# A change to a kernel

A Trainium2 kernel in raw Bass. Each change is traced through the code before it is run; then its result is given, and at the end why.

## The inputs

From the reference program:

~~~python
kernel_name = 'mk_seq_preln_d1_jaxref_r4_a7e169'
~~~

The reference program's inputs, by name, type and shape:

~~~text
L0_attn_x: float32 [4, 512, 512]
L0_attn_w_qkv: float32 [512, 1536]
L0_attn_w_out: float32 [512, 512]
L0_attn_ln_scale: float32 [32]
L0_attn_ln_bias: float32 [32]
L0_ffn_gate_weight: float32 [16, 512]
L0_ffn_expert_bias: float32 [16]
L0_ffn_gate_proj: float32 [16, 256, 512]
L0_ffn_up_proj: float32 [16, 256, 512]
L0_ffn_down_proj: float32 [16, 512, 256]
L0_ffn_shared_gate: float32 [256, 512]
L0_ffn_shared_up: float32 [256, 512]
L0_ffn_shared_down: float32 [512, 256]
~~~

## The kernel

This version passes the check below. Parts that the changes do not touch are left out, as marked.

~~~python
from contextlib import ExitStack
import numpy as np
import concourse.bass as bass
from concourse import mybir
F32 = mybir.dt.float32
F16 = mybir.dt.float16
I32 = mybir.dt.int32
ALU = mybir.AluOpType
ACT = mybir.ActivationFunctionType
AX_X = mybir.AxisListType.X
P = 128
B, N, E = 4, 512, 512
H, D = 16, 32
HG = P // D
NG = H // HG
T = B * N
MB = N // P
EC = E // P
NX, TOPK, NGR, GTOP = 16, 4, 4, 2
GSZ = NX // NGR
FF = 256
FC = FF // P
ROUTE_SCALE = 2.5
EPS = 1e-5
TB = T // P
RT = T * TOPK // P + NX
NT = TB + RT
WC = 32
XW = E + WC
XS, WS = 1024.0, 256.0
HMAX = 4096.0
NC6 = EC + FC
HC = NC6 // 2
PIECE = HC * E // 2
JB = T // P
NCOL = NX * JB
CH = NCOL // P
NEG = 1.0e30
class Tile:
    def __init__(self, r, lo):
        self.r, self.lo, self.par = r, lo, lo % 2
    def at(self, d=0):
        return self.lo + d if self.r is None else self.r * 2 + (self.lo + d)
    def plus(self, d):
        return Tile(self.r, self.lo + d)
    def uses(self, d=0):
        return self.lo // 2 + 1 + d if self.r is None else self.r + (self.lo // 2 + 1 + d)
    def is_(self, n):
        return self.r is None and self.lo == n
    def below(self, n):
        return self.r is None and self.lo < n
    def shared(self):
        return self.lo < TB
def tile_pairs(eng, lo, hi, step):
    with eng.Fori(0, (hi - lo) // 2) as r:
        step(Tile(r, lo))
        step(Tile(r, lo + 1))
def constants():
# ... lines 59 to 71 left out
    c["tie16"] = np.tile((e[None, :] < e[:, None]).reshape(1, NX * NX), (P, 1))
    g = np.arange(NGR)
    c["tie4"] = np.tile((g[None, :] < g[:, None]).reshape(1, NGR * NGR), (P, 1))
    c["iota"] = np.tile(np.arange(NCOL)[None, :], (P, 1))
# ... lines 76 to 82 left out
def build(nc, x, w_qkv, w_out, ln_scale, ln_bias, gate_w, expert_bias, w_experts, cst, out):
    ctx = ExitStack()
    with ctx:
        sb = lambda n, s, d=F32: ctx.enter_context(nc.sbuf_tensor(n, s, d))
        sem = lambda n: ctx.enter_context(nc.semaphore(n))
        x1_dram = nc.dram_tensor("x1_scratch", [TB, P, E], F32, kind="Internal").ap()
        xn_dram = nc.dram_tensor("xn_scratch", [T + P, XW], I32, kind="Internal").ap()
        w16_dram = nc.dram_tensor("w16_scratch", [(NX + 1) * P, 2, NC6, E], F16, kind="Internal").ap()
        EW = EC * 2 * FF
        arena = sb("arena", [P, (NX + 1) * EW])
        EARLY = 5
        SPLIT = 3
# ... lines 95 to 97 left out
        top = [(EARLY + SPLIT) * EW]
        def over(shape):
            n = int(np.prod(shape))
            a = arena[:, top[0]:top[0] + n]
            top[0] += n
            assert top[0] <= (NX + 1) * EW
            return a.rearrange("p (a b) -> p a b", a=shape[0]) if len(shape) == 2 else a
        gu = arena[:].bitcast(F16).rearrange("p (e h c n) -> p e h c n", e=NX + 1, h=2, c=EC)
        wqkv = over([EC, 3 * E])
        wout = over([EC, E])
        xnT = over([EC, N])
        qT = over([NG, N])
        kT = over([NG, N])
        s_sq = over([HG, N])
        xres = over([MB, E])
        C = {k: sb("c_" + k, [P, v.shape[1]]) for k, v in cst.items()}
        ident = C["ident"][:]
        ident16 = sb("ident16", [P, P], F16)
        ln_s, ln_b = sb("ln_s", [P, 1]), sb("ln_b", [P, 1])
# ... lines 117 to 131 left out
        sa = lambda n, s, d=F32: att.enter_context(nc.sbuf_tensor(n, s, d))
        xin = sa("xin", [P, MB, E])
        vtok = sa("vtok", [P, MB, E])
        qkn = sa("qkn", [P, 2 * E])
        s_p4 = sa("s_p4", [P, 2, HG, N])
        t1, t2 = s_sq[:, 0:2, :].rearrange("p j n -> p (j n)"), s_sq[:, 2:4, :].rearrange("p j n -> p (j n)")
        xn2 = s_p4[:, 0]
        x2T = s_p4[:, 1, 0:2, :].rearrange("p j (c n) -> p j c n", c=EC)
        ra = sa("ra", [P, MB * TOPK, P], F16)
        rb = sa("rb", [P, MB * TOPK, NCOL], F16)
        cmp = rb[:].rearrange("p i n -> p (i n)").bitcast(F32)
# ... lines 143 to 159 left out
        sm = lambda n, s, d=F32: moe.enter_context(nc.sbuf_tensor(n, s, d))
# ... lines 161 to 174 left out
        bank = [ctx.enter_context(nc.psum_tensor(f"bank{i}", [P, 512], F32)) for i in range(8)]
        quad = lambda bk: bk[:].rearrange("p (c n) -> p c n", c=4)
# ... lines 177 to 184 left out
        var1, std1, xn_ready = sem("var1"), sem("std1"), sem("xn_ready")
        xT_ps, xT_sb, qkv_ps = sem("xT_ps"), sem("xT_sb"), sem("qkv_ps")
        rope_parts, centred, squares, hvar, hstd, qkn_ready = map(sem, (
            "rope_parts", "centred", "squares", "hvar", "hstd", "qkn_ready"))
        v_sb, qkT_ps, qkT_sb = sem("v_sb"), sem("qkT_ps"), sem("qkT_sb")
        scores_ps, sq_done, p4_done, p4_masked, pv_done, att_done = map(sem, (
            "scores_ps", "sq_done", "p4_done", "p4_masked", "pv_done", "att_done"))
        proj_ps, x1_ready, var2, std2, xn2_ready = map(sem, ("proj_ps", "x1_ready", "var2", "std2", "xn2_ready"))
        x2T_ps, x2T_sb, logits_ps, scores_sig, sel_ready, pos_ps, ab_ready, tab_ps = map(sem, (
            "x2T_ps", "x2T_sb", "logits_ps", "scores_sig", "sel_ready", "pos_ps", "ab_ready", "tab_ps"))
# ... lines 195 to 208 left out
        NCST = len(cst) + 6
        block = ctx.enter_context(nc.Block())
        FIRST = 9
        def all_tiles(eng, step, routing):
            for t in range(FIRST):
                step(Tile(None, t))
                routing(t)
            tile_pairs(eng, FIRST, TB - 1, step)
            for t in range(TB - 1, TB + 3):
                step(Tile(None, t))
            tile_pairs(eng, TB + 3, NT - 1, step)
            step(Tile(None, NT - 1))
        @block.sync
        def _(sp):
            sp.dma_start(xin[:], x[0]).then_inc(xin_in, 16)
            for k, v in cst.items():
                sp.dma_start(C[k][:], v).then_inc(consts_in, 16)
# ... lines 226 to 239 left out
            def load_half(n):
                if n >= 2:
                    sp.wait_ge(lo_done, 2 * (n - 1))
                e, j = divmod(n, 2)
                sp.dma_start(stage[:, j], w_experts[e][:, j]).then_inc(stage_in[j], 16)
            def store_half(n):
                sp.wait_ge(lo_done, 2 * (n + 1))
                e, j = divmod(n, 2)
                sp.dma_start(w16_dram[e * P:e * P + P, :, HC * j:HC * j + HC, :].rearrange("p h c n -> p h (c n)"),
                             halves[:, j]).then_inc(halves_out[j], 16)
            def load_expert(e):
                sp.dma_start(gu[:, bass.ds(e, 1)].rearrange("p a h c n -> p (a h) (c n)"),
                             w16_dram[bass.ds(e * P, P), :, 0:EC, :].rearrange("p h c n -> p h (c n)")
                             ).then_inc(experts_in, 16)
            def store_weights(b):
                sp.wait_ge(weights_ready, b + 1)
                sp.dma_start(xn_dram[N * b:N * b + N, E:XW].rearrange("(m p) e -> p m e", p=P),
                             wrow[:].bitcast(I32)).then_inc(weights_out, 16)
            NH = 2 * (NX + 1)
# ... lines 259 to 281 left out
            def load_rows(t):
                k = t.par
                if not t.below(2):
                    sp.wait_ge(gT_ps, t.at(-1))
                sp.dma_start(xg[:, k, 0:E], xn_dram[bass.ds(t.at() * P, P), 0:E]).then_inc(rows_in[k], 16)
            def load_residual(t):
                sp.dma_start(x1r[:, t.par], x1_dram[bass.ds(t.at(), 1)].rearrange("m p e -> p (m e)")
                             ).then_inc(x1r_in[t.par], 16)
            def store_result(t):
                sp.wait_ge(y_sb, t.at(1))
                sp.dma_start(out[bass.ds(t.at() * P, P), :], yy[:, t.par]).then_inc(fin_out[t.par], 16)
            def load_down(t):
                k = t.par
                if not t.below(2):
                    sp.wait_ge(y_ps, t.at(-1))
                e = 0 if t.shared() else sp.value_load(expert_id[0:1, bass.ds(t.at(-TB), 1)], min_val=0, max_val=NX)
                sp.dma_start(wd[:, k].rearrange("p h c n -> p h (c n)"),
                             w16_dram[bass.ds(e * P, P), :, EC:NC6, :].rearrange("p h c n -> p h (c n)")
                             ).then_inc(wd_in[k], 16)
            def shared_step(t):
                if t.r is not None or t.lo < TB - 2:
                    load_rows(t.plus(2))
                if not t.below(3):
                    store_result(t.plus(-3))
                    load_residual(t.plus(-1))
            def shared_and_expert(t):
                shared_step(t)
                load_expert(t.at(EARLY - 1))
            sp.wait_ge(proj_ps, MB * B)
            sp.wait_ge(x1_out, 16 * B)
            sp.wait_ge(xn2_out, 16 * B)
            for t in range(2):
                load_rows(Tile(None, t))
# ... lines 315 to 321 left out
            LATE = NX + 1 - EARLY
# ... lines 323 to 335 left out
        def _(pe):
            pe.wait_ge(consts_in, 16 * NCST)
            pe.wait_ge(memset_done, 1)
            def transposed_rows(b, src, ready, m, done, copied):
                pe.wait_ge(ready, b * MB + (m + 1))
                if m >= 2:
                    pe.wait_ge(copied, b * MB + (m - 1))
                for c in range(EC):
                    mm = pe.transpose(quad(bank[4 + m % 2])[:, c], src[:, m, c * P:c * P + P], ident)
                mm.then_inc(done, 1)
            def qkv(b, m):
                pe.wait_ge(xT_sb, b * MB + (m + 1))
                for w in range(3):
                    if m:
                        pe.wait_ge(*((rope_parts, b * MB + m) if w < 2 else (v_sb, b * MB + m)))
                    for c in range(EC):
                        mm = pe.matmul(bank[w][:], xnT[:, c, m * P:m * P + P], wqkv[:, c, w * E:w * E + E],
                                       start=(c == 0), stop=(c == EC - 1))
                    mm.then_inc(qkv_ps, 1)
            def qk_transposes(b, m):
                pe.wait_ge(qkn_ready, b * MB + (m + 1))
                if m:
                    pe.wait_ge(qkT_sb, b * (2 * MB) + 2 * m)
                for w in range(2):
                    for g in range(NG):
                        mm = pe.transpose(quad(bank[6 + w])[:, g], qkn[:, w * E + g * P:w * E + g * P + P], ident)
                    mm.then_inc(qkT_ps, 1)
            def logits(b, m):
                pe.wait_ge(x2T_sb, b * MB + (m + 1))
                for c in range(EC):
                    mm = pe.matmul(bank[3][:, m * NX:m * NX + NX], x2T[:, m % 2, c, :], gwT[:, c, :],
                                   start=(c == 0), stop=(c == EC - 1))
                if m == MB - 1:
                    mm.then_inc(logits_ps, 1)
            def places(b, bk=bank[4]):
                pe.wait_ge(sel_ready, b + 1)
                for m in range(MB):
                    o = bk[:, m * NX:m * NX + NX]
                    pe.matmul(o, C["before"][:], sel[:, m, :], start=True, stop=False)
                    mm = pe.matmul(o, ones[:], seen[:, m, :], start=False, stop=True)
                mm.then_inc(pos_ps, 1)
            def table(b, bk=bank[5]):
                pe.wait_ge(ab_ready, b + 1)
                for h in range(CH):
                    for i in range(MB * TOPK):
                        mm = pe.matmul(bk[:, h * P:h * P + P], rb[:, i, h * P:h * P + P], ra[:, i, :],
                                       start=(i == 0), stop=(i == MB * TOPK - 1))
                mm.then_inc(tab_ps, 1)
            def sequence(b, before):
                if before is not None:
                    pe.wait_ge(x1_ready, before * MB + 1)
                for m in range(MB):
                    transposed_rows(b, xin, xn_ready, m, xT_ps, xT_sb)
                if before is not None:
                    pe.wait_ge(x1_ready, b * MB)
                pe.wait_ge(wqkv_in, 16)
                for m in range(MB):
                    qkv(b, m)
                    if m:
                        qk_transposes(b, m - 1)
                if before is not None:
                    for m in range(MB):
                        transposed_rows(before, xn2, xn2_ready, m, x2T_ps, x2T_sb)
                        if m:
                            logits(before, m - 1)
                    logits(before, MB - 1)
                qk_transposes(b, MB - 1)
                pe.wait_ge(qkT_sb, b * (2 * MB) + 2 * MB)
                pe.wait_ge(v_sb, b * MB + MB)
                for i in range(NG * MB + 1):
                    if i == 0 and before is not None:
                        pe.wait_ge(scores_sig, b)
                    if i < NG * MB:
                        g, kb = divmod(i, MB)
                        for j in range(HG):
                            if i:
                                pe.wait_ge(sq_done, b * (NG * MB * HG) + (HG * (i - 1) + j + 1))
                            r = slice(D * j, D * j + D)
                            pe.matmul(bank[j][:, 0:N - P * kb], kT[r, g, P * kb:P * kb + P], qT[r, g, P * kb:N],
                                      start=True, stop=True).then_inc(scores_ps, 1)
                    if i:
                        g, kb = divmod(i - 1, MB)
                        if kb == 0 and g:
                            pe.wait_ge(att_done, b * NG + g)
                        for j in range(HG):
                            pe.wait_ge(p4_masked, b * (NG * MB * HG) + (HG * (i - 1) + j + 1))
                            r = slice(D * j, D * j + D)
                            p4 = s_p4[:, (i - 1) % 2, j, 0:N - P * kb]
                            pe.matmul(bank[6][r, P * kb:N], vtok[:, kb, (g * HG + j) * D:(g * HG + j) * D + D], p4,
                                      start=(kb == 0), stop=(kb == MB - 1), skip_group_check=True)
                            mm = pe.matmul(bank[7][r, P * kb:N], ones[:, 0:D], p4,
                                           start=(kb == 0), stop=(kb == MB - 1), skip_group_check=True)
                        mm.then_inc(pv_done, 1)
                    if before is not None:
                        if i == 7:
                            places(before)
                        if i == 15:
                            table(before)
                pe.wait_ge(wout_in, 16)
                pe.wait_ge(att_done, b * NG + NG)
                for m in range(MB):
                    for g in range(NG):
                        mm = pe.matmul(bank[m][:], attT[:, g, m * P:m * P + P], wout[:, g, :],
                                       start=(g == 0), stop=(g == NG - 1))
                    mm.then_inc(proj_ps, 1)
            sequence(0, None)
            with pe.Fori(0, B - 1) as r:
                sequence(r + 1, r)
            for m in range(MB):
                transposed_rows(B - 1, xn2, xn2_ready, m, x2T_ps, x2T_sb)
                if m:
                    logits(B - 1, m - 1)
            logits(B - 1, MB - 1)
            def gather_T(t):
                k = t.par
                if t.shared():
                    pe.wait_ge(rows_in[k], t.uses() * 16)
                else:
                    pe.wait_ge(xg_in[k], t.plus(-TB).uses() * 16)
                if not t.below(2):
                    pe.wait_ge(gT_sb, t.at(-1))
                for c in range(2 * EC):
                    mm = pe.transpose(oct16(bank[k])[:, c], xg[:, k, 0:E].bitcast(F16)[:, c * P:c * P + P], ident16[:])
                mm.then_inc(gT_ps, 1)
            def gate_up(t, e, chunks):
                k = t.par
                for c in chunks:
                    for xh, wh in ((0, 0), (0, 1), (1, 0)):
                        w = gu[:, 0, wh, c, :] if e is None else gu[:, bass.ds(e, 1), wh, c, :]
                        mm = pe.matmul(bank[2 + k][:], xgT[:, k, xh * EC + c, :], w,
                                       start=(c == 0 and xh + wh == 0), stop=(c == EC - 1 and xh == 1))
                return mm
            def hidden_T(t):
                k = t.par
                pe.wait_ge(h_ready, t.at(1))
                if not t.below(1):
                    pe.wait_ge(hT_sb, t.at())
                for c in range(2 * FC):
                    mm = pe.transpose(oct16(bank[4])[:, c], h16[:, k, c // FC, (c % FC) * P:(c % FC) * P + P], ident16[:])
                mm.then_inc(hT_ps, 1)
            def down(t):
                k = t.par
                pe.wait_ge(hT_sb, t.at(1))
                pe.wait_ge(wd_in[k], 16 if t.shared() else t.plus(-TB).uses(1) * 16)
                if not t.below(2):
                    pe.wait_ge(y_sb, t.at(-1))
                for c in range(FC):
                    for hh_, wh in ((0, 0), (0, 1), (1, 0)):
                        mm = pe.matmul(bank[5 + k][:], hT[:, k, hh_ * FC + c, :], wd[:, k, wh, c, :],
                                       start=(c == 0 and hh_ + wh == 0), stop=(c == FC - 1 and hh_ == 1))
                mm.then_inc(y_ps, 1)
# ... lines 487 to 501 left out
            def routing(t):
# ... lines 503 to 506 left out
                elif t == 6:
                    pe.wait_ge(sel_ready, B + 1)
                    pe.matmul(bank[7][:, 0:NX], ones[:], seen[:, 0, :], start=True, stop=True).then_inc(count_ps, 1)
                elif t == 7:
                    pe.wait_ge(tiles_known, 1)
                    for h in range(CH):
                        pe.matmul(bank[7][:, 0:RT], slot_tab[:, h, :], tile_hot[:, h, :], start=(h == 0), stop=(h == CH - 1))
                    for h in range(CH):
                        mm = pe.matmul(bank[7][:, RT:2 * RT], C["col_id"][:, h * P:h * P + P], tile_hot[:, h, :],
                                       start=(h == 0), stop=(h == CH - 1))
                    mm.then_inc(ids_ps, 1)
                    pe.wait_ge(ids_ready, 1)
            pe.wait_ge(experts_in, 16 * EARLY)
# ... lines 520 to 524 left out
        def _(act):
            act.wait_ge(consts_in, 16 * NCST)
            act.wait_ge(memset_done, 1)
            def split_hi(j, q):
                a = slice(q * PIECE, q * PIECE + PIECE)
                act.activation(halves[:, j, 0, a], stage[:, j, a], ACT.Copy, scale=WS).then_inc(hi_done, 1)
            def split_next(b, i):
                j, q = i // 2 % 2, i % 2
                if q == 0:
                    act.wait_ge(stage_in[j], b * (16 * MB) + 16 * (i // 4 + 1))
                    if i >= 4 or not isinstance(b, int):
                        act.wait_ge(halves_out[j], b * (16 * MB) + 16 * (i // 4))
                split_hi(j, q)
            def copy_rows(b, m):
                act.wait_ge(x2T_ps, b * MB + (m + 1))
                act.activation(x2T[:, m % 2], quad(bank[4 + m % 2]), ACT.Copy).then_inc(x2T_sb, 1)
            def gate_scores(b):
                act.wait_ge(logits_ps, b + 1)
                act.activation(sc[:].rearrange("p m e -> p (m e)"), bank[3][:, 0:MB * NX], ACT.Sigmoid).then_inc(scores_sig, 1)
            def qkT(b, m):
                for w, dst in enumerate((qT, kT)):
                    act.wait_ge(qkT_ps, b * (2 * MB) + (2 * m + w + 1))
                    act.activation(dst[:, :, m * P:m * P + P], quad(bank[6 + w]), ACT.Identity,
                                   bias=ln_b[:, 0:1], scale=ln_s[:, 0:1]).then_inc(qkT_sb, 1)
            def deviation(n):
                act.wait_ge(var1, n)
                act.activation(sd[:], mv[:, :, 1], ACT.Sqrt, bias=eps[:, 0:1]).then_inc(std1, 1)
            def sequence(b, before):
                for m in range(MB):
                    act.wait_ge(xT_ps, b * MB + (m + 1))
                    act.activation(xnT[:, :, m * P:m * P + P], quad(bank[4 + m % 2]), ACT.Copy).then_inc(xT_sb, 1)
                for m in range(MB):
                    act.wait_ge(qkv_ps, b * (3 * MB) + (3 * m + 3))
                    if m == 0 and before is not None:
                        act.wait_ge(xn2_out, b * 16)
                    act.activation(vtok[:, m, :], bank[2][:], ACT.Copy).then_inc(v_sb, 1)
                    act.wait_ge(centred, b * MB + (m + 1))
                    act.activation(t2[:], t1[:], ACT.Square).then_inc(squares, 1)
                    act.wait_ge(hvar, b * MB + (m + 1))
                    act.activation(hs[:, 1, :], hs[:, 0, :], ACT.Sqrt, bias=eps[:, 0:1], scale=1.0 / D).then_inc(hstd, 1)
                    if m:
                        qkT(b, m - 1)
                if before is not None:
                    for m in range(MB):
                        copy_rows(before, m)
                    gate_scores(before)
                qkT(b, MB - 1)
                for i in range(NG * MB):
                    kb = i % MB
                    for j in range(HG):
                        n = HG * i + j
                        act.wait_ge(scores_ps, b * (NG * MB * HG) + (n + 1))
                        if i:
                            act.wait_ge(p4_done, b * (NG * MB * HG) + (n - HG + 1))
                        act.activation(s_sq[:, j, 0:N - P * kb], bank[j][:, 0:N - P * kb], ACT.Square).then_inc(sq_done, 1)
                    split_next(b, i)
                    if i == 13:
                        deviation(b + 2)
                act.wait_ge(var2, b + 1)
                act.activation(sd[:], mv[:, :, 1], ACT.Sqrt, bias=eps[:, 0:1]).then_inc(std2, 1)
                for m in range(MB):
                    act.wait_ge(xn2_ready, b * MB + (m + 1))
                    act.activation(xn16[:, m, 0, :], xn2[:, m, :], ACT.Copy, scale=XS).then_inc(xhi_done, 1)
            deviation(1)
            sequence(0, None)
            with act.Fori(0, B - 1) as r:
                sequence(r + 1, r)
            for m in range(MB):
# ... lines 593 to 596 left out
            def copy_hidden(t):
                k = t.par
                act.wait_ge(hT_ps, t.at(1))
                if not t.below(2):
                    act.wait_ge(y_ps, t.at(-1))
                act.activation(hT[:, k], oct16(bank[4])[:, 0:2 * FC], ACT.Copy).then_inc(hT_sb, 1)
            def copy_T(t):
                k = t.par
                act.wait_ge(gT_ps, t.at(1))
                if not t.below(2):
                    act.wait_ge(gu_ps, t.at(-1))
                act.activation(xgT[:, k], oct16(bank[k]), ACT.Copy).then_inc(gT_sb, 1)
            def step(t):
                k = t.par
                if not t.is_(NT - 1):
                    copy_T(t.plus(1))
                if not t.is_(0):
                    copy_hidden(t.plus(-1))
                act.wait_ge(gu_ps, t.at(1))
                if not t.below(2):
                    act.wait_ge(up_used, t.at(-1))
                act.activation(sg[:, k], bank[2 + k][:, 0:FF], ACT.Silu, scale=1.0 / (XS * WS)).then_inc(silu_done, 1)
            copy_T(Tile(None, 0))
            all_tiles(act, step, lambda t: None)
            copy_hidden(Tile(None, NT - 1))
        @block.gpsimd
        def _(pool):
# ... lines 624 to 631 left out
            pool.wait_ge(consts_in, 16 * NCST)
            def sequence(b):
                for n in range(NG * MB * HG):
                    pool.wait_ge(p4_done, b * (NG * MB * HG) + (n + 1))
                    d = s_p4[:, (n // HG) % 2, n % HG, 0:P]
                    pool.tensor_tensor(d, d, C["causal"][:], ALU.mult).then_inc(p4_masked, 1)
            sequence(0)
            with pool.Fori(0, B - 1) as r:
                sequence(r + 1)
            def weight(t):
                k = t.par
                pool.wait_ge(gT_ps, t.at(1))
                pool.wait_ge(h_ready, t.at(-1))
                e = pool.value_load(expert_id[0:1, bass.ds(t.at(-TB), 1)], min_val=0, max_val=NX)
                pool.tensor_copy(wr[:, k:k + 1], xg[:, k, E:XW].bitcast(F32)[:, bass.ds(e, 1)]
                                 ).then_inc(weights_here, 1)
            def gather_numbers(t, again=False):
                if not t.below(TB + 2):
                    pool.wait_ge(xg_in[t.par], t.plus(-TB).uses(0 if again else -1) * 16)
                pool.tensor_copy(gidx[:, t.par:t.par + 1], row_id[:, bass.ds(t.at(-TB), 1)]).then_inc(numbers, 1)
            def scatter_numbers(t):
                pool.tensor_copy(sidx[:, t.par:t.par + 1], row_id[:, bass.ds(t.at(-TB), 1)]).then_inc(numbers, 1)
            def gather(t):
                k = t.par
                pool.indirect_dma_start(out=xg[:, k], out_offset=None, in_=xn_dram,
                                        in_offset=bass.IndirectOffsetOnAxis(ap=gidx[:, k:k + 1], axis=0)
                                        ).then_inc(xg_in[k], 16)
            def scatter(t):
                k = t.par
                pool.indirect_dma_start(out=out, out_offset=bass.IndirectOffsetOnAxis(ap=sidx[:, k:k + 1], axis=0),
                                        in_=yy[:, k], in_offset=None, compute_op=ALU.add).then_inc(added, 16)
            def weight_and_rows(t):
                weight(t.plus(-2))
                pool.wait_ge(weights_here, t.at(-1 - TB))
                pool.wait_ge(numbers, t.at(-1 - TB) * 2 if not t.below(TB + 4) else t.at(2 - TB))
                if t.is_(NT - 1):
                    gather_numbers(t.plus(-1), again=True)
                else:
                    gather_numbers(t.plus(1))
                gather(t)
            def step(t):
                weight_and_rows(t)
                pool.wait_ge(y_sb, t.at(-3))
                pool.wait_ge(added, t.at(-4 - TB) * 16)
                scatter_numbers(t.plus(-3))
                scatter(t.plus(-4))
# ... lines 678 to 718 left out
        def _(dve):
# ... lines 720 to 723 left out
            def norm_stats(m, src, last):
                dve.bn_stats(st[:, m, :], src[:, m, :])
                if last is not None:
                    dve.drain()
                    for k in range(MB):
                        i = dve.bn_aggr(mv[:, k, :], st[:, k, :])
                    i.then_inc(last, 1)
            def normed(dst, src, ready):
                dve.reciprocal(sd[:], sd[:])
                dve.drain()
                for m in range(MB):
                    dve.tensor_scalar(dst[:, m, :], src[:, m, :], mv[:, m, 0:1], sd[:, m:m + 1],
                                      ALU.subtract, ALU.mult).then_inc(ready, 1)
            def split_lo(j, q):
                a = slice(q * PIECE, q * PIECE + PIECE)
                dve.scalar_tensor_tensor(out=halves[:, j, 1, a], in0=stage[:, j, a], scalar=WS, in1=halves[:, j, 0, a],
                                         op0=ALU.mult, op1=ALU.subtract).then_inc(lo_done, 1)
            dve.tensor_copy(ident16[:], C["ident16"][:]).then_inc(chain, 1)
            fl = lambda a: a.rearrange("p m e -> p (m e)")
            n1, n2 = MB * NGR, MB * NGR * 2
            oh = oh4[:].rearrange("p (m k e) -> p m k e", m=MB, k=TOPK)
            row = lambda a: a.unsqueeze(2).to_broadcast([P, MB, TOPK, NX])
            member = lambda a: a.unsqueeze(2).to_broadcast([P, n1, GSZ])
            groups = lambda a: fl(a).rearrange("p (g s) -> p g s", s=GSZ)
            def compare(val, n):
                q = "p (m e f) -> p m e f"
                c1 = cmp1[:, 0:MB * n * n].rearrange(q, m=MB, e=n)
                c2 = cmp2[:, 0:MB * n * n].rearrange(q, m=MB, e=n)
                f = val.unsqueeze(2).to_broadcast([P, MB, n, n])
                e = val.unsqueeze(3).to_broadcast([P, MB, n, n])
                dve.tensor_tensor(c1, f, e, ALU.is_gt)
                dve.tensor_tensor(c2, f, e, ALU.is_equal)
                dve.drain()
            def ranks(dst, n, tie):
                q = "p (m e f) -> p m e f"
                c1 = cmp1[:, 0:MB * n * n].rearrange(q, m=MB, e=n)
                c2 = cmp2[:, 0:MB * n * n].rearrange(q, m=MB, e=n)
                dve.tensor_tensor(c2, c2, tie.rearrange("p (e f) -> p e f", e=n).unsqueeze(1).to_broadcast(
                    [P, MB, n, n]), ALU.mult)
                dve.drain()
                dve.tensor_tensor(c1, c1, c2, ALU.add)
                dve.drain()
                dve.tensor_reduce(dst, c1, AX_X, ALU.add)
                dve.drain()
            def group_sums(b):
                dve.tensor_copy(tok4[:], C["token"][:, bass.ds(b * MB, MB)])
                dve.wait_ge(scores_sig, b + 1)
                dve.tensor_tensor(bi[:], sc[:], ebias[:].unsqueeze(1).to_broadcast([P, MB, NX]), ALU.add)
                dve.drain()
# ... lines 773 to 786 left out
            def group_choice():
                gs = gp[:, 6, 0:n1].rearrange("p (m g) -> p m g", m=MB)
                compare(gs, NGR)
                ranks(gp[:, 7, 0:n1].rearrange("p (m g) -> p m g", m=MB), NGR, C["tie4"][:])
                dve.tensor_scalar(gp[:, 5, 0:n1], gp[:, 7, 0:n1], float(GTOP), None, ALU.is_lt)
                dve.drain()
                dve.tensor_scalar(gp[:, 4, 0:n1], gp[:, 5, 0:n1], NEG, -NEG, ALU.mult, ALU.add)
                dve.tensor_tensor(groups(mb[:]), groups(bi[:]), member(gp[:, 5, 0:n1]), ALU.mult)
                dve.drain()
                dve.tensor_tensor(groups(mb[:]), groups(mb[:]), member(gp[:, 4, 0:n1]), ALU.add)
                dve.drain()
            def expert_choice():
                ranks(rank[:], NX, C["tie16"][:])
                dve.tensor_scalar(sel[:], rank[:], float(TOPK), None, ALU.is_lt)
                dve.drain()
                for m in range(MB):
                    i = dve.tensor_tensor(seen[:, m + 1, :], seen[:, m, :], sel[:, m, :], ALU.add)
                    if m == MB - 1:
                        i.then_inc(sel_ready, 1)
                    dve.drain()
# ... lines 807 to 823 left out
            def chosen(dst, val):
                c1 = cmp1[:, 0:MB * TOPK * NX].rearrange("p (m k e) -> p m k e", m=MB, k=TOPK)
                dve.tensor_tensor(c1, oh, val, ALU.mult)
                dve.drain()
                dve.tensor_reduce(dst, c1, AX_X, ALU.add)
                dve.drain()
            def choice_values():
                chosen(ek[:], C["iota"][:, 0:NX].unsqueeze(1).unsqueeze(1).to_broadcast([P, MB, TOPK, NX]))
# ... lines 832 to 847 left out
            def place_rows(m):
                for i in range(m * TOPK, m * TOPK + TOPK):
                    dve.tensor_scalar(ra[:, i, :], C["iota"][:, 0:P], kf[:, 0, i:i + 1], None, ALU.is_equal)
                    k = dve.tensor_scalar(rb[:, i, :], C["iota"][:], kf[:, 1, i:i + 1], tok4[:, i // TOPK:i // TOPK + 1],
                                          ALU.is_equal, ALU.mult)
                if m == MB - 1:
                    k.then_inc(ab_ready, 1)
            def add_table(b, bk=bank[5]):
                dve.wait_ge(tab_ps, b + 1)
                dve.tensor_tensor(slot_tab[:].rearrange("p h r -> p (h r)"), slot_tab[:].rearrange("p h r -> p (h r)"),
                                  bk[:, 0:NCOL], ALU.add)
            def first_norm_stats(n):
                dve.wait_ge(xin_in, n * 16)
                for m in range(MB):
                    norm_stats(m, xin, var1 if m == MB - 1 else None)
            def first_norm(n):
                dve.wait_ge(std1, n)
                normed(xin, xin, xn_ready)
            def finish(b, g):
                dve.wait_ge(pv_done, b * (NG * MB) + (g * MB + MB))
                dve.reciprocal(rec, bank[7][:])
                dve.drain()
                dve.tensor_tensor(attT[:, g, :], bank[6][:], rec, ALU.mult).then_inc(att_done, 1)
            def sequence(b, before):
                for m in range(MB):
                    dve.drain()
                    dve.wait_ge(qkv_ps, b * (3 * MB) + (3 * m + 2))
# ... lines 875 to 888 left out
                    dve.tensor_scalar(hs[:, 0, :], hs[:, 0, :], 1.0 / D, None, ALU.mult)
                    dve.drain()
                    dve.tensor_tensor(heads(t1), heads(t1), per_head(hs[:, 0, :]), ALU.subtract).then_inc(centred, 1)
                    dve.wait_ge(squares, b * MB + (m + 1))
                    dve.tensor_reduce(hs[:, 0, :], heads(t2), AX_X, ALU.add).then_inc(hvar, 1)
                    dve.wait_ge(hstd, b * MB + (m + 1))
                    dve.reciprocal(hs[:, 2, :], hs[:, 1, :])
                    dve.drain()
                    if m:
                        dve.wait_ge(qkT_ps, b * (2 * MB) + 2 * m)
                    dve.tensor_tensor(heads(qkn[:]), heads(t1), per_head(hs[:, 2, :]), ALU.mult).then_inc(qkn_ready, 1)
                for i in range(NG * MB):
                    kb = i % MB
                    if i >= 2:
                        dve.wait_ge(pv_done, b * (NG * MB) + (i - 1))
                    for j in range(HG):
                        dve.wait_ge(sq_done, b * (NG * MB * HG) + (HG * i + j + 1))
                        s2 = s_sq[:, j, 0:N - P * kb]
                        dve.tensor_tensor(s_p4[:, i % 2, j, 0:N - P * kb], s2, s2, ALU.mult).then_inc(p4_done, 1)
                    if i and kb == 0:
                        finish(b, i // MB - 1)
                    dve.wait_ge(hi_done, b * (NG * MB) + (i + 1))
                    split_lo(i // 2 % 2, i % 2)
                    if before is not None:
# ... lines 913 to 936 left out
                for m in range(MB):
                    dve.wait_ge(proj_ps, b * MB + (m + 1))
                    dve.tensor_tensor(xres[:, m, :], xres[:, m, :], bank[m][:], ALU.add).then_inc(x1_ready, 1)
                dve.drain()
                for m in range(MB):
# ... lines 942 to 995 left out
            def find_rows():
                dve.wait_ge(ids_ps, 1)
                dve.tensor_scalar(free[:], bank[7][:, 0:RT], 0.0, C["free_row"][:, 0:1], ALU.is_equal, ALU.mult)
                dve.drain()
                dve.scalar_tensor_tensor(out=free[:], in0=bank[7][:, 0:RT], scalar=-1.0, in1=free[:],
                                         op0=ALU.add, op1=ALU.add)
                dve.tensor_copy(expert_id[:], bank[7][:, RT:2 * RT])
                dve.drain()
                dve.tensor_copy(row_id[:], free[:]).then_inc(ids_ready, 1)
# ... lines 1005 to 1065 left out
            def step(t):
                hidden(t)
                if not t.is_(0):
                    output(t.plus(-1))
            all_tiles(dve, step, routing)
            output(Tile(None, NT - 1))
def kernel(**inputs):
# ... lines 1073 to 1082 left out
    arrays = {
# ... lines 1084 to 1086 left out
        "ln_scale": put(np.tile(a["attn_ln_scale"], HG)[:, None]),
        "ln_bias": put(np.tile(a["attn_ln_bias"], HG)[:, None]),
        "gate_w": put(a["ffn_gate_weight"].T.reshape(EC, P, NX).transpose(1, 0, 2)),
        "expert_bias": put(np.tile(a["ffn_expert_bias"][None, :], (P, 1))),
# ... lines 1091 to 1094 left out
    dram = lambda n, v: nc.dram_tensor(n, v.shape, F32, kind="ExternalInput").ap()
    aps = {k: dram(k, v) for k, v in arrays.items()}
    cst = {k: dram("const_" + k, v) for k, v in consts.items()}
    out = nc.dram_tensor("out", (T + P, E), F32, kind="ExternalOutput").ap()
# ... lines 1099 to 1103 left out
~~~

## The check

Each version is built for the chip and then run in the instruction-level simulator with its race detector on. The run must end, and the outputs must be finite and agree with the reference within bounds. A version can fail by a data race, a semaphore race, a deadlock, NaN or inf, wrong values, a read of memory that it has not written, or a refusal by the build. The simulator fills memory that was never written with NaN and refuses most reads of bytes that still belong to an earlier tile.

## Change 1, to the kernel above

~~~diff
--- before.py
+++ after.py
@@ -28,6 +28,7 @@
 WC = 32
 XW = E + WC
 XS, WS = 1024.0, 256.0
+QS = 64.0
 HMAX = 4096.0
 NC6 = EC + FC
 HC = NC6 // 2
@@ -106,8 +107,7 @@
         wqkv = over([EC, 3 * E])
         wout = over([EC, E])
         xnT = over([EC, N])
-        qT = over([NG, N])
-        kT = over([NG, N])
+        q16, k16 = (over([NG, N]).bitcast(F16).rearrange("p g (h n) -> p h g n", h=2) for _ in range(2))
         s_sq = over([HG, N])
         xres = over([MB, E])
         C = {k: sb("c_" + k, [P, v.shape[1]]) for k, v in cst.items()}
@@ -136,6 +136,7 @@
         s_p4 = sa("s_p4", [P, 2, HG, N])
         t1, t2 = s_sq[:, 0:2, :].rearrange("p j n -> p (j n)"), s_sq[:, 2:4, :].rearrange("p j n -> p (j n)")
         xn2 = s_p4[:, 0]
+        qk32 = s_p4[:, 1, 2:4, :]
         x2T = s_p4[:, 1, 0:2, :].rearrange("p j (c n) -> p j c n", c=EC)
         ra = sa("ra", [P, MB * TOPK, P], F16)
         rb = sa("rb", [P, MB * TOPK, NCOL], F16)
@@ -187,8 +188,10 @@
         rope_parts, centred, squares, hvar, hstd, qkn_ready = map(sem, (
             "rope_parts", "centred", "squares", "hvar", "hstd", "qkn_ready"))
         v_sb, qkT_ps, qkT_sb = sem("v_sb"), sem("qkT_ps"), sem("qkT_sb")
-        scores_ps, sq_done, p4_done, p4_masked, pv_done, att_done = map(sem, (
-            "scores_ps", "sq_done", "p4_done", "p4_masked", "pv_done", "att_done"))
+        qk_lo = sem("qk_lo")
+        p4_done = [sem("p4_done_even"), sem("p4_done_odd")]
+        scores_ps, sq_done, p4_masked, pv_done, att_done = map(sem, (
+            "scores_ps", "sq_done", "p4_masked", "pv_done", "att_done"))
         proj_ps, x1_ready, var2, std2, xn2_ready = map(sem, ("proj_ps", "x1_ready", "var2", "std2", "xn2_ready"))
         x2T_ps, x2T_sb, logits_ps, scores_sig, sel_ready, pos_ps, ab_ready, tab_ps = map(sem, (
             "x2T_ps", "x2T_sb", "logits_ps", "scores_sig", "sel_ready", "pos_ps", "ab_ready", "tab_ps"))
@@ -308,6 +311,7 @@
                 shared_step(t)
                 load_expert(t.at(EARLY - 1))
             sp.wait_ge(proj_ps, MB * B)
+            sp.wait_ge(xT_sb, MB * (B + 1))
             sp.wait_ge(x1_out, 16 * B)
             sp.wait_ge(xn2_out, 16 * B)
             for t in range(2):
@@ -383,36 +387,38 @@
                 mm.then_inc(tab_ps, 1)
             def sequence(b, before):
                 if before is not None:
-                    pe.wait_ge(x1_ready, before * MB + 1)
-                for m in range(MB):
-                    transposed_rows(b, xin, xn_ready, m, xT_ps, xT_sb)
-                if before is not None:
                     pe.wait_ge(x1_ready, b * MB)
                 pe.wait_ge(wqkv_in, 16)
                 for m in range(MB):
                     qkv(b, m)
                     if m:
                         qk_transposes(b, m - 1)
+                    if before is not None and m == 2:
+                        for k in range(2):
+                            transposed_rows(before, xn2, xn2_ready, k, x2T_ps, x2T_sb)
                 if before is not None:
-                    for m in range(MB):
+                    logits(before, 0)
+                    for m in range(2, MB):
                         transposed_rows(before, xn2, xn2_ready, m, x2T_ps, x2T_sb)
-                        if m:
-                            logits(before, m - 1)
+                        logits(before, m - 1)
                     logits(before, MB - 1)
                 qk_transposes(b, MB - 1)
-                pe.wait_ge(qkT_sb, b * (2 * MB) + 2 * MB)
+                pe.wait_ge(qk_lo, b * (2 * MB) + 2 * MB)
                 pe.wait_ge(v_sb, b * MB + MB)
                 for i in range(NG * MB + 1):
-                    if i == 0 and before is not None:
-                        pe.wait_ge(scores_sig, b)
                     if i < NG * MB:
                         g, kb = divmod(i, MB)
-                        for j in range(HG):
-                            if i:
+                        order = [(n, j) for n in range(3) for j in range(HG)]
+                        for n, j in sorted(order, key=lambda nj: nj[1]) if i == 0 else order:
+                            if i and n == 0:
                                 pe.wait_ge(sq_done, b * (NG * MB * HG) + (HG * (i - 1) + j + 1))
-                            r = slice(D * j, D * j + D)
-                            pe.matmul(bank[j][:, 0:N - P * kb], kT[r, g, P * kb:P * kb + P], qT[r, g, P * kb:N],
-                                      start=True, stop=True).then_inc(scores_ps, 1)
+                            if i == 0 and n == 0 and j == 3 and before is not None:
+                                pe.wait_ge(scores_sig, b)
+                            r, kh, qh = slice(D * j, D * j + D), n // 2, n % 2
+                            mm = pe.matmul(bank[j][:, 0:N - P * kb], k16[r, kh, g, P * kb:P * kb + P],
+                                           q16[r, qh, g, P * kb:N], start=(n == 0), stop=(n == 2))
+                            if n == 2:
+                                mm.then_inc(scores_ps, 1)
                     if i:
                         g, kb = divmod(i - 1, MB)
                         if kb == 0 and g:
@@ -432,12 +438,20 @@
                         if i == 15:
                             table(before)
                 pe.wait_ge(wout_in, 16)
-                pe.wait_ge(att_done, b * NG + NG)
-                for m in range(MB):
-                    for g in range(NG):
+                pe.wait_ge(sq_done, b * (NG * MB * HG) + NG * MB * HG)
+                for g in range(NG):
+                    pe.wait_ge(att_done, b * NG + (g + 1))
+                    for m in range(MB):
                         mm = pe.matmul(bank[m][:], attT[:, g, m * P:m * P + P], wout[:, g, :],
                                        start=(g == 0), stop=(g == NG - 1))
-                    mm.then_inc(proj_ps, 1)
+                        if g == NG - 1:
+                            mm.then_inc(proj_ps, 1)
+                for m in range(MB):
+                    if m == 1 and before is not None:
+                        pe.wait_ge(x1_ready, b * MB + 1)
+                    transposed_rows(b + 1, xin, xn_ready, m, xT_ps, xT_sb)
+            for m in range(MB):
+                transposed_rows(0, xin, xn_ready, m, xT_ps, xT_sb)
             sequence(0, None)
             with pe.Fori(0, B - 1) as r:
                 sequence(r + 1, r)
@@ -542,50 +556,73 @@
                 act.wait_ge(logits_ps, b + 1)
                 act.activation(sc[:].rearrange("p m e -> p (m e)"), bank[3][:, 0:MB * NX], ACT.Sigmoid).then_inc(scores_sig, 1)
             def qkT(b, m):
-                for w, dst in enumerate((qT, kT)):
+                for w, dst in enumerate((q16, k16)):
                     act.wait_ge(qkT_ps, b * (2 * MB) + (2 * m + w + 1))
-                    act.activation(dst[:, :, m * P:m * P + P], quad(bank[6 + w]), ACT.Identity,
+                    act.activation(dst[:, 0, :, m * P:m * P + P], quad(bank[6 + w]), ACT.Identity,
+                                   bias=ln_b[:, 0:1], scale=ln_s[:, 0:1])
+                    if m or not isinstance(b, int):
+                        act.wait_ge(qk_lo, b * (2 * MB) + (2 * m + w - 1))
+                    act.activation(qk32[:, w, :].rearrange("p (c n) -> p c n", c=4), quad(bank[6 + w]), ACT.Identity,
                                    bias=ln_b[:, 0:1], scale=ln_s[:, 0:1]).then_inc(qkT_sb, 1)
             def deviation(n):
                 act.wait_ge(var1, n)
                 act.activation(sd[:], mv[:, :, 1], ACT.Sqrt, bias=eps[:, 0:1]).then_inc(std1, 1)
+            def copy_first(b, m):
+                act.wait_ge(xT_ps, b * MB + (m + 1))
+                act.activation(xnT[:, :, m * P:m * P + P], quad(bank[4 + m % 2]), ACT.Copy).then_inc(xT_sb, 1)
             def sequence(b, before):
-                for m in range(MB):
-                    act.wait_ge(xT_ps, b * MB + (m + 1))
-                    act.activation(xnT[:, :, m * P:m * P + P], quad(bank[4 + m % 2]), ACT.Copy).then_inc(xT_sb, 1)
                 for m in range(MB):
                     act.wait_ge(qkv_ps, b * (3 * MB) + (3 * m + 3))
                     if m == 0 and before is not None:
                         act.wait_ge(xn2_out, b * 16)
                     act.activation(vtok[:, m, :], bank[2][:], ACT.Copy).then_inc(v_sb, 1)
+                    if m:
+                        qkT(b, m - 1)
+                    if before is not None and m == MB - 1:
+                        copy_rows(before, 0)
+                        copy_rows(before, 1)
                     act.wait_ge(centred, b * MB + (m + 1))
-                    act.activation(t2[:], t1[:], ACT.Square).then_inc(squares, 1)
+                    act.activation(t2, t1, ACT.Square).then_inc(squares, 1)
                     act.wait_ge(hvar, b * MB + (m + 1))
                     act.activation(hs[:, 1, :], hs[:, 0, :], ACT.Sqrt, bias=eps[:, 0:1], scale=1.0 / D).then_inc(hstd, 1)
-                    if m:
-                        qkT(b, m - 1)
                 if before is not None:
-                    for m in range(MB):
-                        copy_rows(before, m)
-                    gate_scores(before)
+                    copy_rows(before, 2)
+                    copy_rows(before, 3)
                 qkT(b, MB - 1)
+                def fourth(i, j):
+                    act.wait_ge(sq_done, b * (NG * MB * HG) + (HG * i + j + 1))
+                    if i >= 2:
+                        act.wait_ge(pv_done, b * (NG * MB) + (i - 1))
+                    w = N - P * (i % MB)
+                    act.activation(s_p4[:, i % 2, j, 0:w], s_sq[:, j, 0:w], ACT.Square).then_inc(p4_done[1], 1)
                 for i in range(NG * MB):
                     kb = i % MB
                     for j in range(HG):
-                        n = HG * i + j
-                        act.wait_ge(scores_ps, b * (NG * MB * HG) + (n + 1))
+                        if i == 0 and j == 3 and before is not None:
+                            gate_scores(before)
+                        act.wait_ge(scores_ps, b * (NG * MB * HG) + (HG * i + j + 1))
                         if i:
-                            act.wait_ge(p4_done, b * (NG * MB * HG) + (n - HG + 1))
-                        act.activation(s_sq[:, j, 0:N - P * kb], bank[j][:, 0:N - P * kb], ACT.Square).then_inc(sq_done, 1)
+                            act.wait_ge(p4_done[j % 2], b * (NG * MB * 2) + (2 * i - 1 + j // 2))
+                        act.activation(s_sq[:, j, 0:N - P * kb], bank[j][:, 0:N - P * kb], ACT.Square,
+                                       scale=1.0 / (QS * QS)).then_inc(sq_done, 1)
+                        if j == 2:
+                            fourth(i, 1)
+                    fourth(i, 3)
                     split_next(b, i)
                     if i == 13:
                         deviation(b + 2)
+                copy_first(b + 1, 0)
+                copy_first(b + 1, 1)
                 act.wait_ge(var2, b + 1)
                 act.activation(sd[:], mv[:, :, 1], ACT.Sqrt, bias=eps[:, 0:1]).then_inc(std2, 1)
+                copy_first(b + 1, 2)
+                copy_first(b + 1, 3)
                 for m in range(MB):
                     act.wait_ge(xn2_ready, b * MB + (m + 1))
                     act.activation(xn16[:, m, 0, :], xn2[:, m, :], ACT.Copy, scale=XS).then_inc(xhi_done, 1)
             deviation(1)
+            for m in range(MB):
+                copy_first(0, m)
             sequence(0, None)
             with act.Fori(0, B - 1) as r:
                 sequence(r + 1, r)
@@ -632,7 +669,8 @@
             pool.wait_ge(consts_in, 16 * NCST)
             def sequence(b):
                 for n in range(NG * MB * HG):
-                    pool.wait_ge(p4_done, b * (NG * MB * HG) + (n + 1))
+                    i, j = divmod(n, HG)
+                    pool.wait_ge(p4_done[j % 2], b * (NG * MB * 2) + (2 * i + j // 2 + 1))
                     d = s_p4[:, (n // HG) % 2, n % HG, 0:P]
                     pool.tensor_tensor(d, d, C["causal"][:], ALU.mult).then_inc(p4_masked, 1)
             sequence(0)
@@ -739,6 +777,8 @@
                 dve.scalar_tensor_tensor(out=halves[:, j, 1, a], in0=stage[:, j, a], scalar=WS, in1=halves[:, j, 0, a],
                                          op0=ALU.mult, op1=ALU.subtract).then_inc(lo_done, 1)
             dve.tensor_copy(ident16[:], C["ident16"][:]).then_inc(chain, 1)
+            dve.tensor_scalar(ln_s[:], ln_s[:], QS, None, ALU.mult)
+            dve.tensor_scalar(ln_b[:], ln_b[:], QS, None, ALU.mult)
             fl = lambda a: a.rearrange("p m e -> p (m e)")
             n1, n2 = MB * NGR, MB * NGR * 2
             oh = oh4[:].rearrange("p (m k e) -> p m k e", m=MB, k=TOPK)
@@ -868,6 +908,11 @@
                 dve.reciprocal(rec, bank[7][:])
                 dve.drain()
                 dve.tensor_tensor(attT[:, g, :], bank[6][:], rec, ALU.mult).then_inc(att_done, 1)
+            def split_qk(b, m):
+                for w, dst in enumerate((q16, k16)):
+                    dve.wait_ge(qkT_sb, b * (2 * MB) + (2 * m + w + 1))
+                    dve.tensor_tensor(dst[:, 1, :, m * P:m * P + P], qk32[:, w, :].rearrange("p (c n) -> p c n", c=4),
+                                      dst[:, 0, :, m * P:m * P + P], ALU.subtract).then_inc(qk_lo, 1)
             def sequence(b, before):
                 for m in range(MB):
                     dve.drain()
@@ -889,6 +934,8 @@
                     dve.tensor_scalar(hs[:, 0, :], hs[:, 0, :], 1.0 / D, None, ALU.mult)
                     dve.drain()
                     dve.tensor_tensor(heads(t1), heads(t1), per_head(hs[:, 0, :]), ALU.subtract).then_inc(centred, 1)
+                    if m:
+                        split_qk(b, m - 1)
                     dve.wait_ge(squares, b * MB + (m + 1))
                     dve.tensor_reduce(hs[:, 0, :], heads(t2), AX_X, ALU.add).then_inc(hvar, 1)
                     dve.wait_ge(hstd, b * MB + (m + 1))
@@ -897,14 +944,15 @@
                     if m:
                         dve.wait_ge(qkT_ps, b * (2 * MB) + 2 * m)
                     dve.tensor_tensor(heads(qkn[:]), heads(t1), per_head(hs[:, 2, :]), ALU.mult).then_inc(qkn_ready, 1)
+                split_qk(b, MB - 1)
                 for i in range(NG * MB):
                     kb = i % MB
                     if i >= 2:
                         dve.wait_ge(pv_done, b * (NG * MB) + (i - 1))
-                    for j in range(HG):
+                    for j in (0, 2):
                         dve.wait_ge(sq_done, b * (NG * MB * HG) + (HG * i + j + 1))
                         s2 = s_sq[:, j, 0:N - P * kb]
-                        dve.tensor_tensor(s_p4[:, i % 2, j, 0:N - P * kb], s2, s2, ALU.mult).then_inc(p4_done, 1)
+                        dve.tensor_tensor(s_p4[:, i % 2, j, 0:N - P * kb], s2, s2, ALU.mult).then_inc(p4_done[0], 1)
                     if i and kb == 0:
                         finish(b, i // MB - 1)
                     dve.wait_ge(hi_done, b * (NG * MB) + (i + 1))
~~~

### Trace

1. Hunks in order.
 - QS = 64.
 - qT/kT become q16/k16, fp16 hi/lo halves in the same arena bytes.
 - qk32 aliases s_p4[:,1,2:4].
 - New semaphore qk_lo; p4_done becomes an even/odd pair.
 - SP gains a wait for xT_sb 20.
 - PE: first transposes move to the end of the preceding sequence (bank4/bank5). x2T transposes 0 and 1 move after qkv(2). Scores take three fp16 matmuls in banks 0-3. The projection runs g outer.
 - ACT: qkT writes hi and fp32, fourth() writes odd heads, copy_first moves to the sequence end, gate_scores moves to i=0, j=3.
 - Pool waits on the pair. DVE scales ln_s/ln_b, adds split_qk and does only heads 0 and 2.

2. Shapes. `over([NG, N])` is [P,4,512] fp32, 2048 words. The bitcast gives 4x1024 fp16, and "p g (h n) -> p h g n" gives [P,2,4,512]. The arena sum is 6144+6x2048 = 18432 = 9x2048, unchanged. Each 128-column hi slice is a [P,4,128] write from a quad bank. Operands are legal.

3. Arithmetic. Both ln_s and ln_b carry 64, so the product carries 4096, and `scale=1.0 / (QS * QS)` inside Square removes it. (kh,qh) runs (0,0),(0,1),(1,0); only lo*lo is dropped. start is at n=0 and stop at n=2 per bank, and head j stays in bank j. Are ln_s writes ordered before ACT reads? ACT qkT(0,0) waits qkT_ps, which follows qkn_ready from DVE, with drains between. Ordered.

4. qk32 reuse. For (m,w), the previous reader is split (m-1,w), count 2m+w-1, and the wait is exactly that. At m=0, b=1, w=0 it is 7, which is split (3,0) of sequence 0. The last is m=3, w=1: 6. The hi write has no increment, but ACT is strict FIFO and the second activation's increment follows it. PE waits qk_lo 8 per sequence before any score. x2T uses planes 0:2 and qk32 planes 2:4, so they are disjoint.

5. Can qkT and split_qk lock? At m=1, ACT copies v, runs qkT(0) and then waits centred 2. DVE raises centred 2 and only then waits qkT_sb. PE did qk_transposes(0) after qkv(1), needing qkn_ready 1. No cycle; the same holds at m=3.

6. p4_done. Per i each half gets 2. ACT overwriting s_sq at i=1, j=0 waits 1; at j=3 waits 2; at i=15, j=3 waits 30, which is the count through i=14. Pool at i=0, j=3 waits odd 2. Each semaphore has one incrementer, DVE or ACT. fourth(2,1) waits pv_done 1, which is the pv of i=0, raised by PE at its i=1. No deadlock.

7. Bank 3 at i=0. PE takes heads 0,1,2, then waits scores_sig b. ACT squares 0,1,2, runs fourth(0,1), then gate_scores needs logits_ps, already issued by PE. The logits are read before head 3 overwrites them.

8. Projection. PE waits for all 64 sq_done, so banks 0-3 are free; att_done g+1 covers attT[:,g]. proj_ps still rises in m order at g=3. This one closes.

9. Bank 4/5 at the sequence end. T(b+1,0) writes bank4, which DVE read for the places. PE's table waited ab_ready, which depends on those values, so it is ordered. T(b+1,1) writes bank5 after x1_ready b*4+1; that wait was kept from the removed block. Exactly where first_norm sits on DVE is left out, but mv and sd are single buffers, so it has to precede the second norm.

10. The next user of banks 4/5 inside the loop is T(before,xn2,0) and (…,1), after qkv(b,2). These have m<2, so transposed_rows waits only xn2_ready. Is ACT's copy_first(b,3) from bank5 done? qkv(b,2) waits `v_sb, b * MB + m`, count b*4+2. ACT raises that after all four copies in its FIFO. Ordered in the loop.

11. The tail after the loop. In the last sequence b=3, so PE does T(4,xin,0..3) into banks 4,5,4,5. T(4,2) waits xT_sb 17 and T(4,3) waits xT_sb 18. Nothing waits 19 or 20 on PE. Next, with no sequence and no qkv between, comes `for m in range(MB): transposed_rows(B - 1, xn2, xn2_ready, m, x2T_ps, x2T_sb)`. At m=0 it waits xn2_ready 13 and writes bank4; there is no `copied` wait since m<2.

12. Does xn2_ready 13 imply copy_first(4,2) has finished reading bank4? ACT's order is copy_first 0, 1, wait var2, Sqrt with std2, then copy_first(b+1,2) and (b+1,3), then the xn16 copies. DVE's normed for xn2 needs std2, which is raised before copy 2. So the chain into xn2_ready leaves ACT ahead of copy 2. The DVE lines between are partly left out, but no wait on xT_sb was added there by this change, and the old code had no reason for one.

13. The consequence: ACT's read of bank4 in copy_first(4,2) and PE's write of bank4 by T(3,xn2,0) have no path between them. The same holds for bank5: copy_first(4,3) against T(3,xn2,1), which waits only xn2_ready 14. The PSUM rule in the Trainium skill makes a TensorE write and a ScalarE access of one bank and quadrant at once a collision, with software required to guard it. All four quadrants are touched on both sides. Before the change, the final x2T transposes followed a whole sequence whose qkv waited xT_sb and v_sb.

14. Would values show it? The copies into xnT of batch "4" are never used, so outputs may be right if ACT is quick. PE's transposed x2T data is not damaged by the read in terms of order. The failure is the unordered pair itself.

15. SP side: xT_sb 20 is reached by copy_first(0..4), so expert loads over xnT and row loads over xin wait for it. Closed.

16. Weighing. Counts, scales and the in-loop reuse hold. The tail reuse of banks 4 and 5 lacks any edge from the last two junk copies on ACT to PE's writes, on every schedule. The race detector should report a PSUM race there. The remaining uncertainty is a hidden DVE wait or a detector that needs actual overlap.

Verdict before the run: it fails with a data race (chance of passing: 17 in 100).

### Result

The version failed with a data race.

~~~text
PsumBankConflict: PSUM bank conflict (core 0): PE WRITE(bank4) and the earlier Activation READ(bank4) both use PSUM bank 4, partitions 0-31, and nothing orders them: the earlier instruction is Activation instruction #615 and engine PE is only synchronized with Activation instructions through #614.
Prior Instruction I-4239 : ACT Activation wait:S[xT_ps]>=R[Activation_tmp_4236] out=[dt.float32@arena_set+24832:[[34816, 128], [512, 4], [1, 128]]] in=[dt.float32@bank4_set:[[512, 128], [1, 512]], 0, 1, 0] func=ActivationFunctionType.Copy  update:S[xT_sb]++1
Current Instruction I-1974 :  PE Matmult wait:S[xn2_ready]>=13 out=[dt.float32@bank4_set:[[512, 128], [1, 128]]] in=[dt.float32@c_ident_set:[[128, 128], [1, 128]], dt.float32@s_p4_set:[[4096, 128], [1, 128]]] start_tensor_calc=True stop_tensor_calc=True is_transpose=True tile_size=(128, 128) tile_position=(0, 0) 
~~~

## Trying a fix

Steps 11 to 13 found it: PE I-1974 is the `transposed_rows(B - 1, ...)` at m=0, waiting only `xn2_ready` 13; Activation #615 is `copy_first(b + 1, 2)` with b=3 on `bank4`. PE needs `xT_sb` 20, which also covers `bank5`.

~~~diff
--- before.py
+++ after.py
@@ -456,4 +456,5 @@
             with pe.Fori(0, B - 1) as r:
                 sequence(r + 1, r)
+            pe.wait_ge(xT_sb, MB * (B + 1))
             for m in range(MB):
                 transposed_rows(B - 1, xn2, xn2_ready, m, x2T_ps, x2T_sb)
~~~

`xT_sb` gains 4 before the sequences and 4 in each of the 4, so 20 means that ACT has read both banks for the last time. PE has raised `xT_ps` to 20 before this wait, and ACT's copies precede its waits on `xn2_ready`, so no cycle arises. In the loop `v_sb` already orders the reuse. The main risk is a second fault in left-out tail code, where the attention and expert buffers may overlap. Chance of passing: 84 in 100.

The patched version passed the check.

The run confirms that the wait for `xT_sb` 20 orders the reported pair, and it shows no second fault; the patched version was not run on a chip. The patch cures the fault. The forecast's "for the last time" is false: ACT reads both banks again in `copy_rows`, and bank 4 again in `copy_hidden`; 20 ends only the `copy_first` reads. For bank 4, 19 would do, so overlap of that transpose with `copy_first(4, 3)` is given up.

## Why change 1 failed

The deciding rule is in the Trainium skill: two engines must not use one PSUM bank and quadrant at once, and the chip does not arbitrate. Before the change, the last x2T transposes followed the last sequence's qkv, whose waits on `xT_sb` and `v_sb` covered every copy of the `xin` transposes. An overlap on a chip would raise PSUM_COLLISION; the run does not show whether the timing would produce one, because no version was run on a chip.

The trace in hindsight. Steps 11 to 13 decided it and hold: the tail has no wait for `xT_sb` 19 or 20, and `xn2_ready` 13 carries ACT's progress only through the std2 Sqrt. Recounted: the arena sum 18432, `qk_lo` 7 and 6, `p4_done` 1, 2 and 30, and `xT_sb` 17 and 18 hold. Step 10 holds too: `v_sb` orders the reuse inside the loop, and the patched version passed with no wait added there. Step 12 rested partly on left-out DVE lines, and step 9 inferred the place of `first_norm` from single buffers. The result settles step 12's doubt for bank 4, and step 16's about the detector. The bank 5 pair of step 13 was not reported; it likely stands by the same argument, and the patched version's wait for 20 covers it.

To carry over. When work for the next trip is moved to the end of a loop body, trace the last trip into the code after the loop: check that the final PSUM reads of the prefetch are ordered before another engine's next use of those banks, especially where a helper skips its wait for the first two uses.
